# A change to a kernel

A Trainium2 kernel in raw Bass. Each change is traced through the code before it is run; then its result is given, and at the end why.

## The inputs

The reference program's inputs, by name, type and shape:

~~~text
L0_attn_x: float32 [4, 1024, 256]
L0_attn_W_xproj: float32 [130, 256]
L0_attn_dt_bias: float32 [2]
L0_attn_A_log: float32 [2]
L0_attn_D: float32 [2]
L0_ffn_w1: float32 [256, 1024]
L0_ffn_b1: float32 [1024]
L0_ffn_w2: float32 [1024, 256]
L0_ffn_b2: float32 [256]
L1_attn_Wqkv: float32 [256, 768]
L1_attn_bqkv: float32 [768]
L1_attn_Wout: float32 [256, 256]
L1_attn_bout: float32 [256]
L1_attn_omega: float32 [2, 16, 16, 32]
L1_attn_quad_nodes: float32 [2]
L1_attn_quad_weights: float32 [2]
L1_ffn_router_w: float32 [8, 256]
L1_ffn_expert_bias: float32 [8]
L1_ffn_w1: float32 [8, 512, 256]
L1_ffn_w3: float32 [8, 512, 256]
L1_ffn_w2: float32 [8, 256, 512]
L1_ffn_sw1: float32 [2, 512, 256]
L1_ffn_sw3: float32 [2, 512, 256]
L1_ffn_sw2: float32 [2, 256, 512]
~~~

## The kernel

This version passes the check below. Parts that the changes do not touch are left out, as marked.

~~~python
from contextlib import ExitStack
import numpy as np
import concourse.bass as bass
from concourse import mybir
F32 = mybir.dt.float32
I32 = mybir.dt.int32
ALU = mybir.AluOpType
ACT = mybir.ActivationFunctionType
AX = mybir.AxisListType
P = 128
BATCH, SEQ, D = 4, 1024, 256
KD = D // P
CHUNK = 128
STEPS = SEQ // CHUNK
# ... lines 15 to 21 left out
EXPERTS, SHARED, TOPK, HID = 8, 2, 2, 512
HM = HID // P
F32R = mybir.dt.float32r
WCOLS = 2 * KD * HID + HM * D
W1AT, W3AT, W2AT = 0, KD * HID, 2 * KD * HID
TILES = STEPS * BATCH
SLOT = 256
EC = 1024
GROUPS = (TILES * P * TOPK - EXPERTS) // SLOT + EXPERTS
SLOTS = GROUPS * SLOT
PARTS = ((0, 0), (0, 1), (1, 0))
ZERO_DMAS = 13
XW = D + 4
ZERO_ROWS = SLOTS // (ZERO_DMAS * P)
SPARE = SLOT
PRIMED = 1
def prime(eng, sems):
    for sem in sems:
        eng.sem_inc(sem, PRIMED)
class Chain:
    def __init__(self, eng, sem, per_turn):
        self.eng, self.sem, self.per_turn, self.base, self.n = eng, sem, per_turn, 0, 0
# ... lines 44 to 47 left out
    def mark(self, ins):
        ins.then_inc(self.sem, 1)
        self.n += 1
    def wait(self):
        self.eng.wait_ge(self.sem, self.base + self.n)
# ... lines 53 to 68 left out
def wait(eng, sem, value):
    if not isinstance(value, int) or value > 0:
        eng.wait_ge(sem, value)
# ... lines 72 to 97 left out
QKT_AT = XTS_AT + 2 * KD * TOK * 4
# ... lines 99 to 106 left out
    def at(name, shape, offset, dt=F32):
        return nc.alloc_sbuf_tensor_at(prefix + name, shape, dt, offset=base + offset)
    def sb(name, shape, dt=F32):
        size = -(-4 * int(np.prod(shape[1:])) // 32) * 32
        span = next(sp for sp in spans if sp[0] + size <= sp[1])
        span[0] += size
        return at(name, shape, span[0] - size, dt)
    return at, sb
class Ahead:
    def __init__(self, nc, ctx, base):
        def at(name, shape, offset, dt=F32):
            return nc.alloc_sbuf_tensor_at("s_" + name, shape, dt, offset=base + offset)
        def sem(name):
            return ctx.enter_context(nc.semaphore("s_" + name))
# ... lines 121 to 132 left out
        self.xr = at("xr", [P, 2, BATCH, XW], XR_AT)
        self.xhl = at("xhl", [P, 2, 2, KD, TOK], XHL_AT, F32R)
        self.raw_in = [sem(f"raw_in{n}") for n in range(NCH)]
        self.x_in = [sem(f"x_in{k}") for k in range(2)]
        self.raw_hi, self.raw_lo, self.turned, self.xhi_ready, self.xlo_ready = (
            sem(n) for n in ("raw_hi", "raw_lo", "turned", "xhi_ready", "xlo_ready"))
# ... lines 139 to 145 left out
def phase_mixer(nc, x, xt, w, per_head, masks, w1, b1, w2, b2, later, ident, x2, xg, zeros_done, arow, drow,
# ... lines 147 to 152 left out
    with ExitStack() as ctx:
        at, sb = placed(nc, ahead.base, "b_", [[AFTER_BQ, ZZ_AT], [RAW_AT, XHL_AT], [AFTER_XHL, nc.sbuf_usable_end - ahead.base]])
        held = []
        def sem(name):
            held.append(nc.alloc_semaphore(name="b_" + name))
            return held[-1]
# ... lines 159 to 190 left out
        xr = at("xr", [P, 2, BATCH, D], QKT_AT)
# ... lines 192 to 198 left out
        after = at("after", [P, NB * P], SQ_AT)
# ... lines 200 to 220 left out
        s = {n: sem(n) for n in names if n != "stored"}
        s["stored"] = x2_stored
        xt_in = [sem(f"xt_in{k}") for k in range(2)]
        first_in = [sem(f"first_in{n}") for n in range(STEPS)]
        xr_in = [sem(f"xr_in{k}") for k in range(2)]
        block = ctx.enter_context(nc.Block())
        MASKS = 16 * 4
        LAST = STEPS - 1
# ... lines 229 to 238 left out
        def flat(ap):
            return ap.rearrange("p k n -> p (k n)")
# ... lines 241 to 263 left out
        def _(sp):
# ... lines 265 to 273 left out
            def store_sums(part):
                lo, hi = NB * parts[part].start, NB * parts[part].stop
                sp.wait_ge(s["rows_out"], 2 * part + 1)
                sp.dma_start(arow.rearrange("c (n l) -> (c n) l", l=P)[lo:hi], turned_rows[0:hi - lo, part, 0]).then_inc(s["rows_stored"], 16)
                sp.wait_ge(s["rows_stored"], 32 * part + 16)
            def store_growth(part):
                lo, hi = NB * parts[part].start, NB * parts[part].stop
                sp.wait_ge(s["rows_out"], 2 * part + 2)
# ... lines 282 to 285 left out
            sp.dma_start(xr[:, 0], x[0]).then_inc(xr_in[0], 16)
            sp.dma_start(w1raw, flat(w1)).then_inc(s["raw_in0"], 16)
# ... lines 288 to 295 left out
            sp.dma_start(w2raw, flat(w2)).then_inc(s["raw_in1"], 16)
            sp.dma_start(xr[:, 1], x[1]).then_inc(xr_in[1], 16)
# ... lines 298 to 301 left out
            def body(i, k):
                more = has_ssd(i) and (not isinstance(i, int) or i + 2 < STEPS)
                if more:
# ... lines 305 to 310 left out
                    sp.dma_start(xr[:, k], x[i + 2]).then_inc(xr_in[k], 16)
# ... lines 312 to 319 left out
                if is_(i, NEXT - 1):
                    sp.wait_ge(s["w_lo"], 2)
                    sp.dma_start(w2raw[:, 0:WQ], flat(wqkv)).then_inc(s["next_in"], 16)
                    sp.dma_start(w2raw[:, WQ:WQ + WO], flat(wout)).then_inc(s["next_in"], 16)
# ... lines 324 to 327 left out
                    sp.wait_ge(s["stored"], PRIMED + 16)
                    sp.dma_start(x0[:], x2[0]).then_inc(x0_in, 16)
                if ends_ffn(i) and not is_(i, STEPS + 1):
                    sp.wait_ge(s["out_ready"], PRIMED + i - 1)
                    sp.dma_start(x2[i - 2], out[:]).then_inc(s["stored"], 16)
                if is_(i, NEXT):
                    sp.wait_ge(s["next_lo"], 1)
                    sp.dma_start(omr, flat(omega)).then_inc(s["omega_in"], 16)
            turns(sp, body)
        @block.gpsimd
        def _(gp):
# ... lines 339 to 342 left out
            def clear(n):
                gp.dma_start(cleared[n], zeros[:]).then_inc(zeros_done, 16)
# ... lines 345 to 377 left out
        def _(pe):
# ... lines 379 to 449 left out
            def body(i, k):
                more = has_ssd(i) and (not isinstance(i, int) or i + 1 < STEPS)
                for m in range(MT):
# ... lines 453 to 472 left out
                    if second(i) and m == 2:
                        decay_rows(1)
                        pe.wait_ge(s["dec_ready"], 4)
                        pe.wait_ge(s["rows_out"], 4)
# ... lines 477 to 525 left out
            def sums_of(part):
# ... lines 527 to 529 left out
                pe.transpose(ps[0:n_rows, O + 1, 0:P], af, ids[:]).then_inc(s["rows_turned"], 1)
# ... lines 531 to 533 left out
            def decay_rows(part):
                n_rows = NB * (parts[part].stop - parts[part].start)
                pe.wait_ge(s["dec_ready"], 2 * part + 1)
                pe.wait_ge(s["rows_out"], 2 * part + 1)
                pe.transpose(ps[0:n_rows, O + 1, P:2 * P], dec[:, 0, parts[part]].rearrange("p c n -> p (c n)"), ids[:]).then_inc(s["rows_turned"], 1)
# ... lines 539 to 550 left out
        def _(act):
# ... lines 552 to 575 left out
            def apply_fed(i):
                if ends_ffn(i) and not is_(i, STEPS + 1):
                    act.wait_ge(s["scales_ready"], i + 1)
                    act.wait_ge(s["stored"], PRIMED + 16 * (i - 2))
# ... lines 580 to 585 left out
            def body(i, k):
                more = has_ssd(i) and (not isinstance(i, int) or i + 1 < STEPS)
                for m in range(MT):
# ... lines 589 to 605 left out
                    if is_(i, NEXT) and m == 2:
                        act.wait_ge(s["next_in"], 32)
                        act.activation(flat(wq[:, 0]), w2raw[:, 0:WQ], ACT.Copy)
                        act.activation(flat(wo[:, 0]), w2raw[:, WQ:WQ + WO], ACT.Copy).then_inc(s["next_hi"], 1)
                    if is_(i, STEPS - 1) and m in (4, 5):
                        next_high(m - 4)
                    if is_(i, STEPS) and m == MT - 1:
                        act.wait_ge(s["omega_scaled"], 1)
                        act.activation(flat(om[:, 0]), omr, ACT.Copy).then_inc(s["omega_hi"], 1)
# ... lines 615 to 650 left out
            act.activation(flat(w1s[:, 0]), w1raw, ACT.Copy).then_inc(s["w1_hi"], 1)
# ... lines 652 to 655 left out
            act.activation(flat(w2s[:, 0]), w2raw, ACT.Copy).then_inc(s["w2_hi"], 1)
# ... lines 657 to 659 left out
        def _(ve):
# ... lines 661 to 664 left out
            ve.tensor_scalar(spare[:], spare[:], SPARE - 1, TILES * P, ALU.bitwise_and, ALU.bitwise_or).then_inc(s["zeros_set"], 1)
# ... lines 666 to 692 left out
            def rows_out(part, n):
                steps = parts[part].stop - parts[part].start
                ve.wait_ge(s["rows_turned"], 2 * part + n + 1)
                ve.tensor_copy(turned_rows[0:steps * NB, part, n], ps[0:steps * NB, O + 1, n * P:(n + 1) * P]).then_inc(s["rows_out"], 1)
# ... lines 697 to 789 left out
            def next_low():
                ve.wait_ge(s["next_hi"], 1)
                ve.tensor_tensor(flat(wq[:, 1]), w2raw[:, 0:WQ], flat(wq[:, 0]).bitcast(F32), ALU.subtract)
                ve.tensor_tensor(flat(wo[:, 1]), w2raw[:, WQ:WQ + WO], flat(wo[:, 0]).bitcast(F32), ALU.subtract).then_inc(s["next_lo"], 1)
# ... lines 794 to 833 left out
            def body(i, k):
# ... lines 835 to 852 left out
                if second(i):
                    rows_out(1, 0)
                    ve.wait_ge(s["w2_hi"], 1)
                    ve.tensor_tensor(flat(w2s[:, 1]), w2raw, flat(w2s[:, 0]).bitcast(F32), ALU.subtract).then_inc(s["w_lo"], 1)
# ... lines 857 to 897 left out
            ve.tensor_tensor(flat(w1s[:, 1]), w1raw, flat(w1s[:, 0]).bitcast(F32), ALU.subtract).then_inc(s["w_lo"], 1)
# ... lines 899 to 903 left out
def phase_attention(nc, x2, bout, masks, x3, routed_w, wlo, ps, ids, rows_out, x2_stored, x3_stored, early, x0, fc, ahead, shared_w):
    with ExitStack() as ctx:
        at, sb = placed(nc, ahead.base, "c_", [[WHL_AT + 8 * KB, WHL_AT + 24 * KB], [WHL_AT + 32 * KB, WHL_AT + 48 * KB],
                                               [AFTER_XHL, nc.sbuf_usable_end - ahead.base], [AFTER_BQ, ZZ_AT + BATCH * D * 4]])
        def sem(name):
            return ctx.enter_context(nc.semaphore("c_" + name))
        wq, wo, om = next_weights(early)
        tri = ahead.tri
        xr = x0
# ... lines 913 to 935 left out
        eraw_in = [sem(f"eraw_in{k}") for k in range(2)]
        elo_out = sem("elo_out")
        ehi_ready = sem("ehi_ready")
        elo_ready = sem("elo_ready")
# ... lines 940 to 944 left out
        s = {n: sem(n) for n in names if n != "stored"}
# ... lines 946 to 950 left out
        LAST = STEPS - 1
# ... lines 952 to 1010 left out
        def _(sp):
            prime(sp, [s[n] for n in ("out_ready", "stored")])
            sp.dma_start(tri[:], masks[0]).then_inc(s["weights_in"], 16)
            sp.dma_start(bo[:], bout.partition_broadcast(P)).then_inc(s["weights_in"], 16)
            sp.dma_start(xr[:], x2[1]).then_inc(s["x_in"], 16)
# ... lines 1016 to 1019 left out
            def body(i):
                if is_step(i + 2) and (not isinstance(i, int) or i + 2 < STEPS):
                    sp.wait_ge(s["x_done"], x_index(i, "FT", 1) + 1)
                    sp.dma_start(xr[:], x2[i + 2]).then_inc(s["x_in"], 16)
# ... lines 1024 to 1026 left out
                if is_step(i - 1) and not last_rows(i):
                    sp.wait_ge(s["out_ready"], PRIMED + i)
                    sp.dma_start(x3[i - 1], out[:]).then_inc(s["stored"], 16)
                if isinstance(i, int) and i == LAST - 1:
                    sp.wait_ge(s["stored"], PRIMED + 16 * 2)
                    for n in range(2):
                        sp.dma_start(ahead.xr[:, n, :, 0:D], x3[n]).then_inc(ahead.x_in[n], 16)
# ... lines 1034 to 1046 left out
        def _(gp):
            def split_expert_weights(i, chunks):
                for c in chunks:
# ... lines 1050 to 1056 left out
                    gp.dma_start(wlo[:, bass.ds(n * EC, EC)], elo[:].bitcast(F32)).then_inc(elo_out, 16)
# ... lines 1058 to 1115 left out
        def _(pe):
# ... lines 1117 to 1121 left out
            def x_step(i, name, a, n):
# ... lines 1123 to 1131 left out
                if name == "FT":
                    if a == 0:
                        pe.wait_ge(s["x_in"], 16 * step)
# ... lines 1135 to 1156 left out
                elif name == "BC":
                    for b in range(BATCH):
                        mm = pe.transpose(ps[:, xp, b * P:(b + 1) * P], cr[:, b, 8 * a:8 * (a + 1), :], ids[:])
# ... lines 1160 to 1189 left out
            def turn_keys(n, u):
                wait(pe, "kr_ready", n)
                for b in range(BATCH):
                    mm = pe.transpose(ps[:, KT, b * P:(b + 1) * P], kf[:, u % 4, b * P:(b + 1) * P], ids[:])
# ... lines 1194 to 1218 left out
            def turn_shared_rows():
                pe.wait_ge(ahead.x_in[0], 16)
                pe.wait_ge(s["clip_done"], PAIRS_ALL)
                for kd in range(KD):
                    for b in range(BATCH):
                        mm = pe.transpose(ps[:, FB + kd, b * P:(b + 1) * P], ahead.xr[:, 0, b, kd * P:(kd + 1) * P], ids[:])
# ... lines 1225 to 1241 left out
        def _(act):
# ... lines 1243 to 1277 left out
            def normalise(i):
                act.wait_ge(s["stats_ready"], i)
                act.wait_ge(x2_stored, PRIMED + 16 * STEPS)
                act.wait_ge(s["stored"], PRIMED + 16 * (i - 1))
# ... lines 1282 to 1284 left out
            def body(i):
                for t in range(PAIRS):
# ... lines 1287 to 1303 left out
                    if 1 <= t <= EPER and (not isinstance(i, int) or 1 <= i < LAST):
                        expert_high(i, t - 1)
                    if isinstance(i, int) and i == LAST and 2 <= t < 4:
# ... lines 1307 to 1309 left out
            with act.Fori(2, LAST) as i:
                body(i)
            body(LAST)
            body(STEPS)
        @block.vector
        def _(ve):
# ... lines 1316 to 1434 left out
            def body(i):
# ... lines 1436 to 1440 left out
                for t in range(PAIRS):
# ... lines 1442 to 1469 left out
                    if isinstance(i, int) and i == LAST and 4 <= t < 6:
                        shared_low(t - 4)
                    if last_rows(i) and t == 4:
                        split_shared_rows()
            body(0)
            body(1)
            with ve.Fori(2, LAST) as i:
# ... lines 1477 to 1483 stand in the diff
            return ctx.enter_context(nc.sbuf_tensor("d_" + name, shape, dt))
        def sem(name):
            return ctx.enter_context(nc.semaphore("d_" + name))
        whl, tri, xr, xhl = ahead.whl, ahead.tri, ahead.xr, ahead.xhl
        fence = sb("fence", [P, (AFTER_XHL - WHL_AT) // 4])
        ones = nc.alloc_sbuf_tensor_at("d_ones", [P, P], F32, offset=ahead.base + ONES_AT)
# ... lines 1490 to 1493 left out
        z = rows_out
        names = ("consts_in", "iota_set", "xt_ready", "logits_done", "lg_ready",
                 "h_done", "silu_done", "g_ready", "ghi_ready", "glo_ready", "g_used", "z_ready", "paid", "stage_in", "staged",
                 "last_ready", "last_out", "kept_out", "diff_ready", "ex_ready", "sel_ready", "sums_done", "sums_read", "routed", "own")
        s = {n: sem(n) for n in names}
        s["stored"] = xs_stored
        s["raw_hi"], s["raw_lo"], s["turned"], s["xhi_ready"], s["xlo_ready"] = (
            ahead.raw_hi, ahead.raw_lo, ahead.turned, ahead.xhi_ready, ahead.xlo_ready)
# ... lines 1502 to 1507 stand in the diff
        LAST = STEPS - 1
        ROWS = 16 * BATCH * TOPK
        T, H, O = 0, 2, 6
        BIG = 3.0e38
        assert W3AT == CC and W2AT == 2 * CC
        whlf = whl[:].rearrange("p t e n -> p t (e n)")
        spare = lambda e, lo, n: wall[:, e, lo:lo + n]
        both = wall[:].rearrange("p e n -> p (e n)")
# ... lines 1516 to 1518 left out
        stage = both[:, 6 * WCOLS:6 * WCOLS + 2 * BATCH * XW].rearrange("p (k b d) -> p k b d", k=2, b=BATCH)
        used = [0]
        def small(*shape):
# ... lines 1522 to 1526 left out
            assert used[0] <= WCOLS
            flat_ = wall[:, 3, lo:lo + n]
# ... lines 1529 to 1533 left out
        lg, cand, oh0, oh1, incl, tmp = (small(TILES, E) for _ in range(6))
        ohs = (oh0, oh1)
        m_ = small(2, TILES)
        idx, ex = small(TILES), small(TILES)
        tot, cum = small(E, TILES), small(E, TILES)
        cnt, cnti = small(6, E), small(E).bitcast(I32)
        te, tf = small(GROUPS + 1, E), small(GROUPS + 1)
        posf, prob = small(TOPK, TILES), small(TOPK, TILES)
# ... lines 1542 to 1547 left out
        def rows_of(n):
            return xr[:, n, :, 0:D] if n < 2 else rows[:, n - 2]
# ... lines 1550 to 1552 left out
        def _(sp):
            def load_rows(n):
                sp.dma_start(rows[:, n - 2], x3[n]).then_inc(rows_in[n - 2], 16)
            def load_expert(e):
                sp.dma_start(wall[:, e], routed_w[:, e]).then_inc(wall_in, 16)
            for dst, src in ((rws, rw), (rbs, rb.partition_broadcast(P)), (ones[:], masks[2])):
# ... lines 1559 to 1561 left out
            sp.wait_ge(x3_stored, PRIMED + 16 * (STEPS - 1))
            load_rows(STEPS - 2)
            sp.wait_ge(s["last_out"], 1)
            sp.dma_start(x3[STEPS - 1], z[:]).then_inc(x3_stored, 16)
            sp.wait_ge(x3_stored, PRIMED + 16 * STEPS)
            load_rows(STEPS - 1)
            for e in range(3):
                load_expert(e)
            sp.wait_ge(s["raw_lo"], NCH)
            for n in range(2):
                sp.dma_start(stage[:, n, :, 0:D], x3[n]).then_inc(s["stage_in"], 16)
# ... lines 1573 to 1578 stand in the diff
                    sp.dma_start(xr[:, k, :, 0:D], x3[i + 2]).then_inc(x_in[k], 16)
                if i == 1:
                    sp.wait_ge(s["xhi_ready"], i + 3)
                    sp.wait_ge(s["routed"], 1)
                    load_expert(3)
                if i == 2:
                    for e in range(SHARED):
                        sp.dma_start(shared_hl[:, e], whl[:, :, e].bitcast(F32)).then_inc(s["kept_out"], 16)
                if i == 3:
                    sp.wait_ge(s["xlo_ready"], i + 3)
                    load_expert(4)
                if i == 4:
                    sp.wait_ge(s["staged"], 2 * ROWS)
                    load_expert(6)
                if i == 5:
                    sp.wait_ge(s["xlo_ready"], LAST)
                    load_expert(5)
            sp.wait_ge(x_in[LAST % 2], 16 * (LAST // 2 + 1))
            sp.dma_start(xs[LAST], xr[:, LAST % 2, :, 0:D]).then_inc(s["stored"], 16)
            sp.wait_ge(s["kept_out"], 16 * SHARED)
        @block.gpsimd
        def _(gp):
            gp.iota(ioti, [[1, E]], channel_multiplier=0).then_inc(s["iota_set"], 1)
            gp.iota(gidxi, [[SLOT, GROUPS + 1]], channel_multiplier=0).then_inc(s["iota_set"], 1)
            gp.iota(rowi, [[P, STEPS], [SEQ, BATCH]], channel_multiplier=1).then_inc(s["iota_set"], 1)
            gp.wait_ge(zeros_done, 16 * ZERO_DMAS)
            gp.wait_ge(s["routed"], 1)
            n_paid = 0
            def scatter(i, src, done):
                gp.tensor_copy(src[:, :, D:XW], pay[:, i * BATCH:(i + 1) * BATCH, :]).then_inc(s["paid"], 1)
                gp.wait_ge(s["paid"], n_paid)
                for b in range(BATCH):
                    for k in range(TOPK):
                        t = i * BATCH + b
                        gp.indirect_dma_start(xg, bass.IndirectOffsetOnAxis(ap=pos[:, k, t:t + 1], axis=0), src[:, b, :], None).then_inc(done, 16)
            for i in (2, 3, 0, 4, 1, 5, 6, 7):
                n_paid += 1
                if i < 2:
                    gp.wait_ge(s["stage_in"], 32)
                    scatter(i, stage[:, i], s["staged"])
                else:
                    gp.wait_ge(x_in[i % 2], 16 * (i // 2 + 1))
                    scatter(i, xr[:, i % 2], scattered[i % 2])
            gp.wait_ge(s["staged"], 2 * ROWS)
            for k in range(2):
                gp.wait_ge(scattered[k], ROWS * (PAIR - 1))
        @block.tensor
        def _(pe):
            def transposes(src):
                for kd in range(KD):
                    for b in range(BATCH):
                        mm = pe.transpose(ps[:, T + kd, b * P:(b + 1) * P], src[:, b, kd * P:(kd + 1) * P], ids[:])
                mm.then_inc(s["turned"], 1)
            def turn_for_logits(n):
                if n < 2:
                    pe.wait_ge(x_in[n], 16)
# ... lines 1635 to 1649 left out
            def sums():
                pe.wait_ge(s["sel_ready"], 1)
                sel = tmp.rearrange("p t e -> p (t e)")
                pe.matmul(ps[:, T, 0:TILES * E], tri[:], sel, start=True, stop=True)
                pe.matmul(ps[:, T + 1, 0:TILES * E], ones[:], sel, start=True, stop=True).then_inc(s["sums_done"], 1)
# ... lines 1655 to 1698 left out
            in_turns(pe, LAST, body)
            for m in range(NM - 2, NM):
                down(LAST - 1, m)
        @block.scalar
        def _(act):
# ... lines 1704 to 1733 left out
            def last_normalise():
                act.wait_ge(s["last_ready"], 1)
                act.wait_ge(x3_stored, PRIMED + 16 * (STEPS - 1))
                for b in range(BATCH):
                    last = act.activation(z[:, b, :], last_z[:, b, :], ACT.Identity, bias=last_small[:, 5, b:b + 1], scale=last_small[:, 3, b:b + 1])
                last.then_inc(s["last_out"], 1)
            copy_turned(0)
            high(2)
            in_turns(act, LAST, body)
        @block.vector
        def _(ve):
            V = ve
            ch = Chain(ve, s["own"], 0)
            by_e = lambda ap: ap.unsqueeze(1).to_broadcast([P, TILES, E])
            by_t = lambda ap: ap.unsqueeze(2).to_broadcast([P, TILES, E])
# ... lines 1749 to 1770 left out
            def chosen(k):
                ch.link(V.tensor_reduce(idx, cand, AX.X, ALU.min))
                ch.link(V.tensor_tensor(ohs[k], by_e(iota), by_t(idx), ALU.is_equal))
                if k == 0:
                    ch.mark(V.tensor_copy(pay[:, :, 0].bitcast(I32), rowi.rearrange("p i b -> p (i b)")))
                    ch.mark(V.tensor_copy(pay[:, :, 1], idx))
# ... lines 1777 to 1780 left out
            def probabilities():
# ... lines 1782 to 1785 left out
                ch.mark(V.tensor_tensor(pay[:, :, 2], prob[:, 0], prob[:, 1], ALU.subtract))
                ch.mark(V.tensor_copy(pay[:, :, 3], prob[:, 1]))
            def running_counts():
                ve.wait_ge(s["sums_done"], 1)
                ch.mark(V.tensor_copy(incl, ps[:, T, 0:TILES * E].rearrange("p (t e) -> p t e", e=E)))
                V.tensor_copy(tot, ps[:, T + 1, 0:TILES * E].rearrange("p (t e) -> p e t", e=E)).then_inc(s["sums_read"], 1)
# ... lines 1792 to 1795 left out
            last = cum[:, :, TILES - 1]
            def expert_counts():
                ch.mark(V.tensor_copy(cnt[:, 0, 0:1], last[:, 0:1]))
                ch.link(V.tensor_tensor(cnt[:, 0, 1:E], last[:, 1:E], last[:, 0:E - 1], ALU.subtract))
                ch.link(V.tensor_scalar(cnti, cnt[:, 0], float(SLOT - 1), None, ALU.add))
                ch.link(V.tensor_scalar(cnti, cnti, SLOT.bit_length() - 1, SLOT.bit_length() - 1, ALU.logical_shift_right, ALU.logical_shift_left))
# ... lines 1802 to 1806 left out
            def groups_of_experts():
# ... lines 1808 to 1810 left out
                ch.mark(V.tensor_scalar(tile_expert[:], tf, float(E - 1), None, ALU.min))
                ch.mark(V.tensor_scalar(tile_expert_f[:], tf, float(E - 1), None, ALU.min))
            def places():
# ... lines 1814 to 1819 left out
                ch.link(V.tensor_scalar(pos[:], posf, -1.0, None, ALU.add))
                ve.sem_inc(s["routed"], 1)
            def output(i, k, before):
                ve.wait_ge(s["g_used"], NM * (i + 1))
                if not isinstance(i, int) or i >= 2:
                    ve.wait_ge(scattered[k], ROWS * before)
                ve.wait_ge(x3_stored, PRIMED + 16 * STEPS)
                wait(ve, s["stored"], 16 * i)
                for half in range(2):
                    bb = slice(2 * half, 2 * half + 2)
                    last_ = ve.tensor_tensor(z[:, bb], ps[:, O + half, :].rearrange("p (b d) -> p b d", b=2), xr[:, k, bb, 0:D], ALU.add)
                last_.then_inc(s["z_ready"], 1)
            def body(j, k):
                i = 2 * j + k
                zeroth, first = is_turn(j, k, 0), is_turn(j, k, 1)
                for m in range(NM):
# ... lines 1836 to 1875 left out
                    elif m == 5 and not zeroth and not is_turn(j, k, LAST - 1):
# ... lines 1877 to 1889 left out
                ch.link(ve.scalar_tensor_tensor(v, half_, 0.25, v, ALU.mult, ALU.add))
                rsqrt(ch, v, r, t_, last_smalli)
                ve.tensor_tensor(nb, mean, r, ALU.mult).then_inc(s["last_ready"], 1)
            low(2)
            ve.wait_ge(s["iota_set"], 3)
            ve.wait_ge(s["consts_in"], 16 * 3)
            ch.mark(V.tensor_copy(iota, ioti))
# ... lines 1897 to 1903 stand in the diff
            return ctx.enter_context(nc.sbuf_tensor("e_" + name, shape, dt))
# ... lines 1905 to 1911 stand in the diff
        slot_is = sb("slot_is", [P, GROUPS, SB])
        xhl = sb("xhl", [P, 2, 2, KD, SLOT], F32R)
        act_h = sb("act_h", [P, HM, SLOT])
        g = sb("g", [P, HM, SLOT])
        ghl = sb("ghl", [P, HM, 2, SLOT], F32R)
        y = sb("y", [P, 2, SB, D])
        ghl7 = sb("ghl7", [P, 4, 2, TOK], F32R)
        rows7 = sb("rows7", [P, BATCH, D])
        stats = sb("stats", [P, TILES + BATCH, 6])
        small = sb("small", [P, 6, TILES + BATCH])
        smalli = sb("smalli", [P, TILES + BATCH], I32)
        three_halves = sb("three_halves", [P, TILES // 2])
        def on_wall(name, shape, offset, dt=F32):
            assert offset + 4 * int(np.prod(shape[1:])) <= WALL_BYTES
            return nc.alloc_sbuf_tensor_at("f_" + name, shape, dt, offset=ahead.base + offset)
        x = on_wall("x", [P, TILES, D], 0)
        o = on_wall("o", [P, TILES, D], 32 * KB)
# ... lines 1929 to 1931 left out
        z7 = rows_out
        act7 = act_h[:].rearrange("p (a b) n -> p a (b n)", a=2)
        g7 = g[:].rearrange("p (a b) n -> p a (b n)", a=2)
        names = ("rows7_in", "turned7", "xhi7", "xlo7", "h7_done", "silu7_done", "g7_ready", "ghi7_ready", "glo7_ready", "g7_used",
                 "x7_in", "z7_ready", "ln_own", "gp_own", "guess_ready", "const_set", "scales_ready", "last_scales", "by_act", "by_gp", "by_dve", "out_stored")
        f = {n: sem("f_" + n) for n in names}
        rows_in = [sem(f"rows_in{k}") for k in range(STEPS)]
        shared_up_in = [sem(f"shared_up_in{k}") for k in range(SHARED)]
        shared_down_in = [sem(f"shared_down_in{k}") for k in range(SHARED)]
# ... lines 1941 to 1950 stand in the diff
        QC = WCOLS // NQ
        assert W2AT == 2 * QC
        T, H, O = 0, 2, 6
        part = [slice(q * QC, (q + 1) * QC) for q in range(NQ)]
        NM = SHARED * HM
        ALL_H = HM * GROUPS
# ... lines 1957 to 1959 left out
        ACT_ROWS, GP_ROWS = (0, 1, 2, 4, 5), (3, 6, 7)
        def expert_of(eng, i):
            return eng.value_load(tile_expert[0:1, bass.ds(i, 1)], min_val=0, max_val=EXPERTS - 1)
        @block.sync
        def _(sp):
            def up_low(e, k):
# ... lines 1966 to 1973 stand in the diff
                    e = expert_of(sp, i + 1)
                    wait(sp, s["h_done"], HM * i)
                    up_low(e, 1 - k)
                    wait(sp, s["g_used"], HM * i)
                    down_low(e, 1 - k)
                if not isinstance(i, int) or i + 2 < GROUPS:
                    sp.wait_ge(s["turned"], i + 1)
                    sp.dma_start(xr[:, k], xgv[i + 2]).then_inc(x_in[k], 16)
                if is_turn(j, k, 0):
                    sp.dma_start(paid[:], xgv[:, :, :, D:XW].rearrange("n p b d -> p n b d")).then_inc(s["paid_in"], 16)
                if is_turn(j, k, GROUPS - 3):
                    sp.dma_start(rows7[:], last_x3).then_inc(f["rows7_in"], 16)
            in_turns(sp, GROUPS, body)
            def shared_up(n):
                k = SLOT_OF[n]
                sp.wait_ge(s["h_done"], HM * (GROUPS - 1 + n))
                sp.dma_start(whl[:, k, :, 0:W2AT].bitcast(F32), shared_hl[:, n, :, 0:W2AT]).then_inc(shared_up_in[n], 16)
            def shared_down(n):
                k = SLOT_OF[n]
                sp.wait_ge(s["g_used"], HM * (GROUPS - 1 + n))
                sp.dma_start(whl[:, k, :, W2AT:WCOLS].bitcast(F32), shared_hl[:, n, :, W2AT:WCOLS]).then_inc(shared_down_in[n], 16)
            def store(i):
                n = P if i % 2 == 0 else P - P // BATCH
                sp.dma_start(out_rows[i][0:n], o[0:n, bb(i)]).then_inc(f["out_stored"], 16)
# ... lines 1998 to 2002 left out
            sp.wait_ge(scattered, 16 * SB * GROUPS)
            for i in range(STEPS):
                sp.dma_start(x[:, bb(i)], xs_rows[i]).then_inc(rows_in[i], 16)
                if i == 3:
                    shared_down(1)
            sp.dma_start(x7[:], last_xs).then_inc(f["x7_in"], 16)
# ... lines 2009 to 2015 left out
            sp.dma_start(last_out, o7[:]).then_inc(f["out_stored"], 16)
            sp.wait_ge(f["out_stored"], 16 * (STEPS + 1))
        @block.gpsimd
        def _(gp):
            gp.wait_ge(wall_in, 16 * EXPERTS)
            def high(e, k):
                gp.tensor_copy(whl[:, k, 0, part[2]], wall[:, e, part[2]]).then_inc(s["whi_gp"], 1)
            def add_rows(i, k):
                gp.wait_ge(s["y_ready"], i + 1)
                wait(gp, scattered, 16 * SB * i)
                for b in range(SB):
                    gp.indirect_dma_start(xs, bass.IndirectOffsetOnAxis(ap=slot_id[:, i, b:b + 1], axis=0), y[:, k, b, :], None,
                                          compute_op=ALU.add).then_inc(scattered, 16)
# ... lines 2029 to 2032 left out
                    wait(gp, s["g_used"], HM * i)
                    high(e, 1 - k)
                if not is_turn(j, k, 0):
                    add_rows(i - 1, 1 - k)
            first = expert_of(gp, 0)
            gp.wait_ge(up_lo_in[0], 16)
            high(first, 0)
            gp.wait_ge(s["whi_gp"], 1)
            gp.tensor_tensor(whl[:, 0, 1, part[2]], wall[:, first, part[2]], whl[:, 0, 0, part[2]].bitcast(F32), ALU.subtract).then_inc(down_lo_in[0], 16)
            gp.wait_ge(xs_stored, 16 * STEPS)
            for i in range(GROUPS):
                body(i // 2, i % 2)
            add_rows(GROUPS - 1, (GROUPS - 1) % 2)
            gp.memset(three_halves[:], 1.5).then_inc(f["const_set"], 1)
            gp.wait_ge(f["const_set"], 1)
            root = Chain(gp, f["gp_own"], 0)
            def newton(h):
                tt = slice(h * HALF * BATCH, (h + 1) * HALF * BATCH)
                mean, v, r, t_, nb = (small[:, k, tt] for k in (0, 2, 3, 4, 5))
# ... lines 2052 to 2069 left out
            gp.wait_ge(scattered, 16 * SB * GROUPS)
        @block.scalar
        def _(act):
            act.wait_ge(wall_in, 16 * EXPERTS)
            def high(e, k):
                act.activation(whl[:, k, 0, part[1]], wall[:, e, part[1]], ACT.Copy).then_inc(s["whi_act"], 1)
            def output(i, k):
                act.wait_ge(s["g_used"], HM * (i + 1))
                act.wait_ge(s["slot_ready"], 1)
                for b in range(SB):
                    last = act.activation(y[:, k, b], ps[:, O + k, b * D:(b + 1) * D], ACT.Copy, scale=slot_pf[:, bass.ds(SB * i + b, 1)])
# ... lines 2081 to 2083 left out
            def body(j, k):
                i = 2 * j + k
                last = is_turn(j, k, GROUPS - 1)
                for m in range(HM):
# ... lines 2088 to 2090 left out
                    act.activation(act_h[:, m], ps[:, H + m, 0:SLOT], ACT.Silu).then_inc(s["silu_done"], 1)
                    if m == 2 and not is_turn(j, k, 0):
                        wait(act, scattered, 16 * SB * (i - 1))
# ... lines 2094 to 2107 left out
            for m in range(NM):
# ... lines 2109 to 2117 left out
                if m == 0:
                    act.wait_ge(scattered, 16 * SB * (GROUPS - 2))
# ... lines 2120 to 2123 left out
        def _(pe):
            def turn(k, i, rows_in):
                pe.wait_ge(x_in[k], 16 * rows_in)
                wait(pe, s["xlo_ready"], i - 1)
                for kd in range(KD):
                    for b in range(SB):
                        mm = pe.transpose(ps[:, T + k, kd * SLOT + b * P:kd * SLOT + (b + 1) * P], xr[:, k, b, kd * P:(kd + 1) * P], ids[:])
                mm.then_inc(s["turned"], 1)
            def turn7():
                pe.wait_ge(f["rows7_in"], 16)
                for kd in range(KD):
                    for b in range(BATCH):
                        mm = pe.transpose(ps[:, T + kd, b * P:(b + 1) * P], rows7[:, b, kd * P:(kd + 1) * P], ids[:])
# ... lines 2137 to 2167 left out
            def down(i, k, m, turn_of=None):
# ... lines 2169 to 2175 left out
                for b in range(SB):
# ... lines 2177 to 2181 left out
            def body(j, k):
                i = 2 * j + k
                for m in range(HM):
# ... lines 2185 to 2194 left out
                    for w, at in enumerate((W1AT, W3AT)):
                        for q in range(3 * KD):
                            kd, (xp, wp) = q // 3, PARTS[q % 3]
                            lo = at + kd * HID + m * P
                            mm = pe.matmul(ps[:, H + m, w * SLOT:(w + 1) * SLOT], whl[:, k, wp, lo:lo + P], xhl[:, k, xp, kd, :],
# ... lines 2200 to 2221 left out
        def _(ve):
            def high(e, k):
                ve.tensor_copy(whl[:, k, 0, part[0]], wall[:, e, part[0]]).then_inc(s["whi_dve"], 1)
# ... lines 2225 to 2243 left out
            def slots():
                ch = Chain(ve, s["slot_own"], 0)
                ve.wait_ge(s["paid_in"], 16)
                of_group = tile_expert_f[:, 0:GROUPS].unsqueeze(2).to_broadcast([P, GROUPS, SB])
# ... lines 2248 to 2253 left out
            ve.wait_ge(wall_in, 16 * EXPERTS)
            first = expert_of(ve, 0)
            high(first, 0)
            for q, ready in ((0, "whi_dve"), (1, "whi_act")):
                ve.wait_ge(s[ready], 1)
                ve.tensor_tensor(whl[:, 0, 1, part[q]], wall[:, first, part[q]], whl[:, 0, 0, part[q]].bitcast(F32), ALU.subtract).then_inc(up_lo_in[0], 8)
            x_high(0, 0)
            x_low(0, 0)
            def body(j, k):
# ... lines 2263 to 2266 left out
                for m in range(HM):
# ... lines 2268 to 2271 left out
                    ve.tensor_tensor(g[:, m], ps[:, H + m, SLOT:2 * SLOT], act_h[:, m], ALU.mult).then_inc(s["g_ready"], 1)
# ... lines 2273 to 2312 left out
            for m in range(NM):
# ... lines 2314 to 2329 left out
                if m == NM - 1:
                    scales(slice(HALF * BATCH, TILES), True)
# ... lines 2332 to 2336 left out
            for b in range(BATCH):
                ve.wait_ge(f["z7_ready"], b // 2 + 1)
                row_stats(TILES + b, z7[:, b, :])
            scales(slice(TILES, TILES + BATCH), False)
            ve.wait_ge(f["last_scales"], 1)
            for b in range(BATCH):
                t = TILES + b
                last = ve.tensor_scalar(o7[:, b, :], z7[:, b, :], small[:, 3, t:t + 1], small[:, 5, t:t + 1], ALU.mult, ALU.add)
            last.then_inc(f["by_dve"], 1)
def build_program(nc, A, out):
    def views(ap):
        return ap.rearrange("(b c p) d -> c p b d", b=BATCH, p=P)
    def in_rows(ap):
        return ap.rearrange("(c p b) d -> c p b d", b=BATCH, p=P)
    x2, x3 = (nc.dram_tensor(n, [TILES * P, D], F32, kind="Internal").ap() for n in ("x2", "x3"))
    arow = nc.dram_tensor("arow", [STEPS, BATCH * HEADS0 * P], F32, kind="Internal").ap()
    drow = nc.dram_tensor("drow", [STEPS, 2, BATCH * HEADS0 * P // 2], F32, kind="Internal").ap()
    xs = nc.dram_tensor("xs", [TILES * P + SPARE, D], F32, kind="Internal").ap()
    xg = nc.dram_tensor("xg", [SLOTS, XW], F32, kind="Internal").ap()
    wlo = nc.dram_tensor("wlo", [P, EXPERTS * WCOLS], F32, kind="Internal").ap()
    shared_hl = nc.dram_tensor("shared_hl", [P, SHARED, 2, WCOLS], F32, kind="Internal").ap()
    flat = lambda ap: ap.rearrange("b t d -> (b t) d")
    with ExitStack() as ctx:
        def sb(name, shape, dt=F32, ctx=ctx):
            return ctx.enter_context(nc.sbuf_tensor(name, shape, dt))
        wall_in = ctx.enter_context(nc.semaphore("wall_in"))
        zeros_done = ctx.enter_context(nc.semaphore("zeros_done"))
        pos = sb("pos", [P, TOPK, TILES], I32)
        pay = sb("pay", [P, TILES, XW - D])
        tile_expert = sb("tile_expert", [P, GROUPS + 1], I32)
        tile_expert_f = sb("tile_expert_f", [P, GROUPS + 1])
        ids = sb("ident", [P, P])
        rows_out = sb("rows_out", [P, BATCH, D])
        x2_stored, x3_stored, xs_stored, x0_in = (ctx.enter_context(nc.semaphore(n)) for n in ("x2_stored", "x3_stored", "xs_stored", "x0_in"))
        ps = ctx.enter_context(nc.psum_tensor("ps", [P, 8, 512], F32))
        ahead = Ahead(nc, ctx, nc.sbuf_base)
        with ExitStack() as front:
            with ExitStack() as place:
                first_rows = sb("first_rows", [P, STEPS - 2, KD, TOK], ctx=place)
            early = sb("early", [P, 2 * KD * 3 * D + 2 * KD * D + 2 * PAIRS * P], F32R, ctx=front)
            x0 = sb("x0", [P, BATCH, D], ctx=front)
            fc = sb("fc", [P, 7], ctx=front)
            phase_mixer(nc, views(flat(A["x"])), A["x_t"], A["w_xproj"], A["per_head"], A["masks"],
                        A["w1"], A["b1"], A["w2"], A["b2"], A["later"], A["ident"], views(x2), xg, zeros_done, arow, drow,
                        ps, ids, rows_out, x2_stored, first_rows, early, x0, x0_in, fc, A["nodes"], A["weights"], A["wqkv"], A["wout"], A["bqkv"], A["omega"], ahead)
            phase_attention(nc, views(x2), A["bout"], A["masks"], views(x3), A["expert_w"], wlo,
# ... lines 2383 to 2393 stand in the diff
    import concourse.bacc as bacc
    from concourse.bass_utils import run_bass_kernel_spmd
    def rows_first(w):
        return w.reshape(-1, P, w.shape[-1]).transpose(1, 0, 2)
    def expert_weights(w1, w3, w2):
        def part(w):
            n = w.shape[0]
# ... lines 2401 to 2419 left out
    arrays = {
# ... lines 2421 to 2424 left out
        "masks": np.stack([k[:, None] <= k[None, :], k[:, None] > k[None, :], np.ones((P, P), bool)]).astype(np.float32),
# ... lines 2426 to 2434 left out
        "expert_w": expert_weights(*map(np.asarray, (L1_ffn_w1, L1_ffn_w3, L1_ffn_w2))),
# ... lines 2436 to 2442 left out
~~~

## The check

Each version is built for the chip and then run in the instruction-level simulator with its race detector on. The run must end, and the outputs must be finite and agree with the reference within bounds. A version can fail by a data race, a semaphore race, a deadlock, NaN or inf, wrong values, a read of memory that it has not written, or a refusal by the build. The simulator fills memory that was never written with NaN and refuses most reads of bytes that still belong to an earlier tile. The race detector takes semaphore waits and drains, with what follows from them, as order. Queue order serves between TensorE's matmuls and transposes, except in the row-tile case below; on another engine it does not order a compute instruction's write after an earlier compute instruction's read, whatever the distance. It also counts as data races, when nothing orders them, two engines on one PSUM bank and 32-partition quadrant, reads included; two matmuls from different row tiles of one tiling mode into one bank and quadrant; and two Pool instructions in which different Q7 cores both read or both write the same 16 partitions, the cores being counted from each operand's start partition. A wait on an engine's compute instruction covers its earlier compute instructions. Most reads of SBUF or PSUM bytes last written under another tensor's name are refused, padding included.

## Change 1, to the kernel above

~~~diff
--- before.py
+++ after.py
@@ -1477,7 +1477,7 @@
                 body(i)
             body(LAST)
             body(STEPS)
-def phase_shared(nc, x3, x3_stored, xs_stored, ps, ids, rows_out, sw, rw, rb, masks, xs, routed_w, wall, wall_in, pos, pay, tile_expert, tile_expert_f, zeros_done, xg, ahead, shared_hl):
+def phase_shared(nc, x3, x3_stored, xs_stored, ps, ids, rows_out, sw, rw, rb, masks, xs, routed_w, wall, wall_in, pos, pay, tile_expert, tile_expert_f, zeros_done, xg, ahead, shared_hl, x_next, x_next_in):
     E = EXPERTS
     with ExitStack() as ctx:
         def sb(name, shape, dt=F32):
@@ -1502,6 +1502,7 @@
         x_in, raw_in = ahead.x_in, ahead.raw_in
         rows_in = [sem(f"rows_in{n}") for n in range(2, STEPS)]
         scattered = [sem(f"scattered{k}") for k in range(2)]
+        assert nc.sbuf_base <= (nc.sbuf_usable_end - 8 * SLOT // P * XW) // 32 * 32, nc.sbuf_base
         block = ctx.enter_context(nc.Block())
         NM = SHARED * HM
         PAIR = STEPS // 2
@@ -1573,6 +1574,13 @@
             load_expert(7)
             for i in range(LAST):
                 k = i % 2
+                if i == LAST - 1:
+                    sp.wait_ge(s["staged"], 2 * ROWS)
+                    for n in range(2):
+                        sp.wait_ge(scattered[n], ROWS * (PAIR - 1))
+                    rows_of_group = xg.rearrange("(n b p) d -> n p b d", p=P, b=SLOT // P)
+                    for n in range(2):
+                        sp.dma_start(x_next[:, n], rows_of_group[n]).then_inc(x_next_in[n], 16)
                 sp.wait_ge(s["z_ready"], i + 1)
                 sp.dma_start(xs[i], z[:]).then_inc(s["stored"], 16)
                 if i + 2 < STEPS:
@@ -1897,7 +1905,7 @@
             ch.mark(V.tensor_copy(gidx, gidxi))
             in_turns(ve, LAST, body)
             output(LAST - 1, 0, PAIR - 1)
-def phase_experts(nc, wall, wall_in, wlo, tile_expert, tile_expert_f, ps, ids, xg, xs, xs_stored, ahead, shared_hl, last_x3, last_xs, last_out, xs_rows, out_rows, rows_out):
+def phase_experts(nc, wall, wall_in, wlo, tile_expert, tile_expert_f, ps, ids, xg, xs, xs_stored, ahead, shared_hl, last_x3, last_xs, last_out, xs_rows, out_rows, rows_out, xr, x_in):
     SB = SLOT // P
     with ExitStack() as ctx:
         def sb(name, shape, dt=F32):
@@ -1905,7 +1913,6 @@
         def sem(name):
             return ctx.enter_context(nc.semaphore("e_" + name))
         whl = sb("whl", [P, 2, 2, WCOLS], F32R)
-        xr = sb("xr", [P, 2, SB, XW])
         paid = sb("paid", [P, GROUPS, SB, XW - D])
         slot_id = sb("slot_id", [P, GROUPS, SB], I32)
         slot_p = sb("slot_p", [P, GROUPS, SB])
@@ -1941,10 +1948,10 @@
         names = ("turned", "whi_dve", "whi_act", "whi_gp", "xhi_ready", "xlo_ready", "h_done", "silu_done", "g_ready",
                  "ghi_ready", "glo_ready", "g_used", "y_ready", "slot_ready", "slot_own", "paid_in")
         s = {n: sem(n) for n in names}
-        x_in = [sem(f"x_in{k}") for k in range(2)]
         scattered = sem("scattered")
         up_lo_in = [sem(f"up_lo_in{k}") for k in range(2)]
         down_lo_in = [sem(f"down_lo_in{k}") for k in range(2)]
+        assert nc.sbuf_base <= (nc.sbuf_usable_end - 8 * SLOT // P * XW) // 32 * 32, nc.sbuf_base
         block = ctx.enter_context(nc.Block())
         xgv = xg.rearrange("(n b p) d -> n p b d", p=P, b=SB)
         NQ = 3
@@ -1966,8 +1973,6 @@
                 sp.dma_start(whl[:, k, 1, 0:W2AT].bitcast(F32), wlo[:, bass.ds(e * WCOLS, W2AT)]).then_inc(up_lo_in[k], 16)
             def down_low(e, k):
                 sp.dma_start(whl[:, k, 1, W2AT:WCOLS].bitcast(F32), wlo[:, bass.ds(e * WCOLS + W2AT, WCOLS - W2AT)]).then_inc(down_lo_in[k], 16)
-            for k in range(2):
-                sp.dma_start(xr[:, k], xgv[k]).then_inc(x_in[k], 16)
             def body(j, k):
                 i = 2 * j + k
                 if not is_turn(j, k, GROUPS - 1):
@@ -2383,11 +2388,13 @@
                             ps, ids, rows_out, x2_stored, x3_stored, early, x0, fc, ahead, A["shared_w"])
         with ExitStack() as inner:
             wall = sb("wall", [P, EXPERTS, WCOLS], ctx=inner)
+            x_next = nc.alloc_sbuf_tensor_at("x_next", [P, 2, SLOT // P, XW], F32, offset=(nc.sbuf_usable_end - 8 * SLOT // P * XW) // 32 * 32)
+            x_next_in = [ctx.enter_context(nc.semaphore(f"x_next_in{k}")) for k in range(2)]
             phase_shared(nc, views(x3), x3_stored, xs_stored, ps, ids, rows_out, A["shared_w"], A["router_w"], A["router_b"], A["masks"],
-                         views(xs[0:TILES * P]), A["expert_w"], wall, wall_in, pos, pay, tile_expert, tile_expert_f, zeros_done, xg, ahead, shared_hl)
+                         views(xs[0:TILES * P]), A["expert_w"], wall, wall_in, pos, pay, tile_expert, tile_expert_f, zeros_done, xg, ahead, shared_hl, x_next, x_next_in)
             phase_experts(nc, wall, wall_in, wlo, tile_expert, tile_expert_f, ps, ids, xg, xs, xs_stored, ahead, shared_hl,
                           views(x3)[STEPS - 1], views(xs[0:TILES * P])[STEPS - 1], views(flat(out))[STEPS - 1],
-                          in_rows(xs[0:TILES * P]), in_rows(flat(out)), rows_out)
+                          in_rows(xs[0:TILES * P]), in_rows(flat(out)), rows_out, x_next, x_next_in)
 def kernel(L0_attn_x, L0_attn_W_xproj, L0_attn_dt_bias, L0_attn_A_log, L0_attn_D, L0_ffn_w1, L0_ffn_b1, L0_ffn_w2, L0_ffn_b2,
            L1_attn_Wqkv, L1_attn_bqkv, L1_attn_Wout, L1_attn_bout, L1_attn_omega, L1_attn_quad_nodes, L1_attn_quad_weights,
            L1_ffn_router_w, L1_ffn_expert_bias, L1_ffn_w1, L1_ffn_w3, L1_ffn_w2, L1_ffn_sw1, L1_ffn_sw3, L1_ffn_sw2):
~~~

### Trace

1. Hunks in order.
- `phase_shared` gains the parameters `x_next, x_next_in`.
- An assert on `nc.sbuf_base` is added before the Block of `phase_shared`.
- In the sync loop at `i == LAST - 1`, waits on `staged` and both `scattered`, then two DMAs xg → `x_next[:, n]`, each incrementing `x_next_in[n]`.
- `phase_experts` gains the parameters `xr, x_in`; its own `xr` and `x_in` are dropped, and an assert is added.
- The first two xg loads at the head of the sync stream of `phase_experts` are removed.
- `build_program` places `x_next` near the end of SBUF, creates two semaphores in the outer `ctx`, and passes both to the two phases.

2. Shapes. XW = 260, SLOT = 256, SLOT // P = 2. `x_next` holds 2*2*260*4 = 4160 bytes per partition. `8 * SLOT // P * XW` runs left to right: 2048 // 128 = 16, times 260 = 4160, so the tensor ends at or just below `usable_end`. The source view `"(n b p) d -> n p b d"` gives [128, 2, 260] per group, the shape of `x_next[:, n]`, and matches the `xgv` that `phase_experts` uses. A plain fp32 copy on the sync queue is legal.

3. Can the new waits be met? ROWS = 16*4*2 = 128 and PAIR = 4. The scatter order is 2, 3, 0, 4, 1, 5, 6, 7. Even ones through `scattered[0]` are 2, 4, 6, giving 384; odd ones are 3, 5, 7, giving 384; `staged` gets 0 and 1, giving 256. The waits ask for 256, 384 and 384, each the final total. No subset of increments can meet them, so no wait is ambiguous.

4. Does a scatter need something the sync engine issues after this point? Scatter 6 waits `x_in[0]` ≥ 16*4 = 64. The attention phase gives 16, then the loop gives 16 at i = 0, 2 and 4: 64 before i = 6. Scatter 7 waits `x_in[1]` ≥ 64: 16, then i = 1, 3, 5, also before i = 6. `stage_in` and `routed` are settled earlier; the sync engine itself waited for `routed` at i = 1 and `staged` at i = 4. Step 6's `output` on the vector engine needs `stored` ≥ 96, which is xs[0..5], issued by i = 5. The pool stream waits for no z value. No cycle forms; the store of xs[6] is only later.

5. Is the DRAM read of xg ordered after every write? Scatters write all 260 columns from `src[:, b, :]`. The full counts on all three semaphores mean all 64 scatters have landed; the Trainium skill's DMA page states that only the full increment shows the data has landed. The zero fills come first: the pool engine does `gp.wait_ge(zeros_done, 16 * ZERO_DMAS)` before any scatter, so the sync engine inherits that order. Padding rows of groups 0 and 1 hold what those fills wrote: 13*128*`ZERO_ROWS`, SLOTS = 39*256 = 9984, ZERO_ROWS = 6, so 9984 rows, all of them.

6. Are the destination bytes free in `phase_shared`? Stack tensors lie below `nc.sbuf_base`, and the assert holds that at or under the start of `x_next`. It stands immediately before the Block; whether hidden lines allocate anything later cannot be seen. `d_ones` sits at `ahead.base + ONES_AT`, and that offset is left out. The printed fence covers WHL_AT to AFTER_XHL, and `whl`, `tri`, `xr` and `xhl` of `ahead` are in that family.

7. Attention tensors can reach the top of SBUF, since one span ends at `usable_end - ahead.base`. Could one still be in use? Those accesses belong to an earlier Block. DMA reads that might outlive it include the `out` stores, which sync covers with `x3_stored` ≥ PRIMED + 112 before its loop. The pool's stores to `wlo` count on `elo_out`, whose last wait is in left-out lines. Since `phase_experts` reads `wlo` with no semaphore of its own, the passing kernel needs that order already. The new DMAs come very late in `phase_shared` in any case.

8. Space in `phase_experts`, in bytes.
- Outer: pos 256, pay 512, two tile_expert 320, ident 512, rows_out 4096: 5696.
- wall 98304.
- Phase: whl 49152, paid 1248, three slot tensors 3*320 = 960, xhl 8192, act_h 4096, g 4096, ghl 8192, y 4096, ghl7 16384, rows7 4096, stats 864, small 864, smalli 160, three_halves 64: 102464.
- Sum 206464; with 4160, 210624.

Against about 208 KiB that leaves about 2,200. The old version held the same 4160 on the stack, so the need is equal to within rounding to 32.

9. Space in `phase_shared` grows by 4160 at its top. wall 96 KiB and 5696 outer are known. Of the fence, whl 48 KiB, xr 8320 and xhl 16384 can be read off, about 72.5 KiB with `tri`, plus whatever else lies between WHL_AT and AFTER_XHL. That makes at least about 175 KiB before the activations, whose lines are left out. The total cannot be formed. Many small tensors sit on `wall`, a sign of tight space. If the room is missing, the added assert stops the build; no printed line shows that it is.

10. Who writes what `turn` reads? `pe.wait_ge(x_in[k], 16 * rows_in)` now waits on `x_next_in[k]`, which reaches 16 from the DMA in `phase_shared`. The later loads, `sp.dma_start(xr[:, k], xgv[i + 2]).then_inc(x_in[k], 16)`, give 32, 48 and so on, as before. For i = 0 the refill of slot 0 with group 2 waits `turned` ≥ 1, and that transpose waited for the first load. At i = 36 group 38 goes into slot 0, making 20 loads; slot 1 gets 19. Both match 39 groups.

11. Names: bytes are written under `x_next` and read under `x_next`, the same handle in both phases. The semaphores belong to the outer `ctx`, so leaving `phase_shared` does not release them while a DMA is in flight. Their names do not collide with `x_in`, which in `phase_shared` remains `ahead.x_in`.

12. The removed loads carried no waits. The refills of `xr` that follow in the sync stream wait on `turned`. `paid` still reads xg in `phase_experts`, after the pool engine's closing waits on all scatters in the earlier Block. The loop variable `n` in the new code is not used afterwards in the loop; `k` is untouched.

13. Weighing. Neither a cycle nor an unordered access appears. The riskiest new access is the early read of xg; `sp.wait_ge(scattered[n], ROWS * (PAIR - 1))`, with the `staged` wait, closes it. The remaining doubt is the unseen space total in `phase_shared`, which would show as a build refusal. The forecast is a pass.

Verdict before the run: it passes the check (chance of passing: 80 in 100).

### Result

The version failed with a data race.

~~~text
RaceCondition: Single-core race (core 0)
WRITE(e_xhl) without proper synchronization with prior op READ(s_xr_60) that updates xs_stored to 128, but this WRITE only waited on xs_stored >= 96. The prior op is SDMA packets on HWDGE queue of SP (qSPDynamicHW) engines 0,1,2,3,4,5,6,7,8,9,10,11,12,13,14,15 (#138 on engine 0).
Prior Instruction I-7282 :  SP DMACopy wait:S[s_x_in1]>=64 out=[dt.float32@xs_set+229376:[[256, 128], [262144, 4], [1, 256]]] in=[dt.float32@s_xr_60_set+1040:[[2080, 128], [260, 4], [1, 256]]] queue=qSPDynamicHW mode=Copy oob_is_err=True cce_op=AluOpType.bypass single_packet=False ant_dge_precooked=True  update:S[xs_stored]+=16
Current Instruction I-13026 : DVE TensorTensor wait:S[e_xhi_ready]>=1 out=[dt.float32r@e_xhl_set+512:[[2048, 128], [1, 512]]] in=[dt.float32@ps_set:[[4096, 128], [1, 512]], dt.float32@e_xhl_set:[[2048, 128], [1, 512]]] op=AluOpType.subtract  update:S[e_xlo_ready]++1
~~~

## Trying a fix

The vector engine writes the low half of `e_xhl` while the store `sp.dma_start(xs[LAST], xr[:, LAST % 2, :, 0:D])` may still read slot 1 of `s_xr`; only its increment brings `xs_stored` to 128. Without the 4160-byte stack `xr`, `e_xhl` starts lower; likely it overlapped that slot before too. The deleted loads at the head of the expert sync stream followed the store on the same rings, so their completion, reached through `turned`, covered its reads. Now `x_next` is loaded at `i == LAST - 1`, ahead of that store, and the chain proves nothing. The vector engine knows 96 only, from step 6's `output`; Pool's wait for 128 does not reach it in time. `phase_shared` must finish its stores before its Block ends: one sync wait there serves every engine.

~~~diff
--- before.py
+++ after.py
@@ -1605,4 +1605,5 @@
             sp.dma_start(xs[LAST], xr[:, LAST % 2, :, 0:D]).then_inc(s["stored"], 16)
             sp.wait_ge(s["kept_out"], 16 * SHARED)
+            sp.wait_ge(s["stored"], 16 * STEPS)
         @block.gpsimd
         def _(gp):
~~~

Seven stores in the loop and the last one raise `xs_stored` by 16 each, from an unprimed start, so 128 is the full total and can be met. All increments are issued by the waiting engine, so no cycle forms. The Block's end, which `kept_out` already relies on, should pass the order to every engine before `e_xhl` is written. No space changes. The remaining risk is another order that the removed loads supplied, hidden by this first message. Chance of passing: 88 in 100.

The patched version passed the check.

The pass confirms that the missing order behind the last store was the fault, and the check finds no other order missing once that wait stands; the patched version was not run on a chip. The patch cures it and keeps the early loads. It gives up the overlap of that store with the start of `phase_experts`, for every engine. The end of the Block is not the only place that would do: a wait for 128 in the vector stream ahead of `x_high(0, 0)` is a narrower one (not run). The earlier overlap was a guess at left-out offsets.

## Why change 1 failed

The rule that decides the case is in the Trainium skill's DMA page: when a later descriptor on an engine's queue completes, an earlier one has finished reading, though not writing. Both transfers lead with 128 partitions, so each uses all 16 engines, and in the passing kernel the rule held on every ring.

A chip could be harmed too: nothing makes the write wait for the store's read, so `xs[LAST]` could receive `e_xhl` values (not run).

The trace in hindsight. Step 12 stopped too early: "The removed loads carried no waits." True, but it never asked what `x_in` proved besides the arrival of the rows. Step 6 checked only the destination of the new DMAs, and step 7 looked for outstanding DMAs over `x_next` alone. No step asked which `ahead` bytes the `e_` tensors cover.

The printed code shows most of it. `wall` starts at the stack position where `ahead.base` was taken, and `e_whl` fills the next 48 KiB. With `ahead.whl` there, then `tri`, `d_ones` and `xr` (offsets left out, so likely), slot 1 of `xr` would start at byte 152640, counted from `ahead.base`. The new `e_xhl` starts at 149664, and its low half of slot 0 covers 151712 to 153760. In the passing kernel it started at 153824, also in slot 1, so queue order was the protection. Step 13's claim of no unordered access falls; the space doubt of step 9 did not come true, since the patched version builds.

To carry over. When a DMA is removed, or moved ahead of an earlier one on the same rings, list what its completion semaphore also proved about the earlier one's reads. Then check that every later write over those source bytes is ordered after the reads in some other way.
